# A change to a kernel

A Trainium2 kernel in Tile. Each change is traced through the code before it is run; then its result is given, and at the end why.

## The kernel

This version passes the check below. Parts that the changes do not touch are left out, as marked.

~~~python
from contextlib import ExitStack, nullcontext
import concourse.bass as bass
import concourse.tile as tile
from concourse import mybir
from concourse.bass import ts
from concourse.masks import make_identity
from concourse._compat import with_exitstack
from concourse.ap import dram_disjoint_views
F32 = mybir.dt.float32
I32 = mybir.dt.int32
AF = mybir.ActivationFunctionType
ALU = mybir.AluOpType
# ... lines 13 to 30 left out
):
    nc = tc.nc
    P = 128
    B, C, S = x.shape
    E, D, FF = w1.shape
    INNER = w_out.shape[0]
    DK = 64
    SCALE = DK ** (-0.5)
    NCC = C // P
    NT = S // P
    NH2 = S // 512
    NPAIR = INNER // P
    NFC = FF // P
    GROUPS = [list(range(B - 1))]
    R = 2
    BR = R * P
    WROW = NCC * FF + NFC * D + NFC + D
    NWB = 3
    NXB = NWB + 1
    dram = ctx.enter_context(tc.tile_pool(name="dram", bufs=1, space=bass.MemoryType.DRAM))
    const = ctx.enter_context(tc.tile_pool(name="const", bufs=1))
    one = ctx.enter_context(tc.tile_pool(name="one", bufs=1))
    two = ctx.enter_context(tc.tile_pool(name="two", bufs=2))
    four = ctx.enter_context(tc.tile_pool(name="four", bufs=4))
    expp = ctx.enter_context(tc.tile_pool(name="expp", bufs=6))
    small = ctx.enter_context(tc.tile_pool(name="small", bufs=6))
    rowp = ctx.enter_context(tc.tile_pool(name="rowp", bufs=3))
    keep = ctx.enter_context(tc.tile_pool(name="keep", bufs=8))
    ps_big = ctx.enter_context(tc.tile_pool(name="ps_big", bufs=3, space=bass.MemoryType.PSUM))
    ps_acc = ctx.enter_context(tc.tile_pool(name="ps_acc", bufs=2, space=bass.MemoryType.PSUM))
    def big(name):
        return ps_big.tile([P, 1024], F32, tag="big", name=name)
    def acc(name):
        return ps_acc.tile([P, 512], F32, tag="acc", name=name)
# ... lines 65 to 67 left out
    for _ in range(3):
# ... lines 69 to 73 left out
    wqkv = const.tile([P, NCC, 3, INNER], F32, name="wqkv")
    w_raw = one.tile([P, NCC, 3 * INNER], F32, tag="res", name="w_raw")
    next_x = two.tile([P, NCC, S], F32, tag="xT", name="xT_0")
    for cc in range(NCC):
        nc.sync.dma_start(next_x[:, cc, :], x[0, ts(cc, P), :])
        nc.sync.dma_start(w_raw[:, cc, :], w_qkv[ts(cc, P), :])
    for t in (2, 0, 1):
        for cc in range(NCC):
            copy = nc.scalar.copy if cc == 0 else nc.vector.tensor_copy
# ... lines 83 to 87 left out
    b_rows = two.tile([NPAIR, 2, P], F32, tag="xb", name="b_rows")
# ... lines 89 to 101 left out
    W_rows = two.tile([P, NCC, D], F32, tag="tr", name="W_rows")
# ... lines 103 to 107 left out
    ident = const.tile([P, P], F32, name="ident")
    make_identity(nc, ident)
    rank = const.tile([P, NT, E], F32, name="rank")
    for e in range(E):
        nc.gpsimd.memset(rank[:, :, e : e + 1], float(E - e))
# ... lines 113 to 116 left out
    NBMAX = max(2 * len(g) * S // BR + E - 1 for g in GROUPS)
# ... lines 118 to 131 left out
    before = const.tile([P, P], F32, name="before")
    nc.gpsimd.affine_select(
# ... lines 134 to 139 left out
        fill=0.0,
# ... lines 141 to 145 left out
    wbs = [const.tile([P, WROW], F32, name=f"wb_{i}") for i in range(NWB)]
    ps = acc("ps_bqk")
    for t in range(2):
        nc.tensor.transpose(ps[:, ts(t, NPAIR)], b_rows[:, t, :], ident[:NPAIR, :NPAIR])
# ... lines 150 to 154 left out
    ps = acc("ps_W")
    for ec in range(NCC):
        for dc in range(NCC):
            nc.tensor.transpose(
                ps[:, dc * D + ec * P : dc * D + (ec + 1) * P], W_rows[:, ec, ts(dc, P)], ident
            )
    WT = const.tile([P, NCC, D], F32, name="WT")
    nc.vector.tensor_copy(WT.rearrange("p dc e -> p (dc e)"), ps)
    ps = acc("ps_r")
    for dc in range(NCC):
        nc.tensor.transpose(ps[:, ts(dc, E)], r_rows[:, ts(dc, P)], ident[:E, :E])
    NG, GC = 4, P // 4
    rT = const.tile([P, NCC, GC], F32, name="rT")
    nc.vector.memset(rT, 0.0)
    nc.vector.tensor_copy(rT[:, :, :E], ps[:, : NCC * E].rearrange("p (dc e) -> p dc e", e=E))
    ps = acc("ps_b1")
    nc.tensor.transpose(ps[:, : E * NFC], b1_rows, ident[: E * NFC, : E * NFC])
    b1T = const.tile([P, E * NFC], F32, name="b1T")
    nc.vector.tensor_copy(b1T, ps[:, : E * NFC])
    NB = NT // NH2
    SQ = 32
    NQ = P // SQ
# ... lines 177 to 183 stand in the diff
            self.mv = small.tile([P, NT, 2], F32, tag="mv", name=f"mv_{name}")
            self.rstd = small.tile([P, NT], F32, tag="rstd", name=f"rstd_{name}")
        def blocks(self, first, end):
            t, mv, rstd = self.t, self.mv, self.rstd
            for i in range(first, end):
                st = small.tile(
                    [P, nc.vector.BN_STATS_DIM], F32, tag="st", name=f"st_{self.name}_{i}"
                )
                nc.vector.bn_stats(st, t[:, i, :])
                nc.vector.bn_aggr(mv[:, i, :], st)
            some = rstd[:, first:end]
            nc.vector.tensor_scalar_add(some, mv[:, first:end, 1], self.eps)
            nc.scalar.activation(some, some, AF.Sqrt)
            nc.vector.reciprocal(some, some)
            for i in range(first, end):
                written = nc.vector.tensor_scalar(
                    self.dst[:, i, :],
                    t[:, i, :],
                    mv[:, i, 0:1],
                    rstd[:, i : i + 1],
                    ALU.subtract,
                    ALU.mult,
                )
            return written
    def layer_norm(t, dst, eps, name):
        return Norm(t, dst, eps, name).blocks(0, NT)
    def to_channels(t, dst, name):
        for cc in range(NCC):
            pt = big(f"pt_{name}_{cc}")
            for i in range(NT):
                nc.tensor.transpose(pt[:, ts(i, P)], t[:, i, ts(cc, P)], ident)
            copied = nc.vector.tensor_copy(dst[:, cc, :], pt)
        return copied
    def prepare():
        zero = wbs[0][:, : 2 * D]
        with tc.issue_after(evicted[0, 0, 1].ins):
            nc.vector.memset(zero, 0.0)
        def fill(group):
            per = E * group.cap // (2 * P)
            return [
                nc.sync.dma_start(
                    group.rows.rearrange("(p c r) d -> p c (r d)", p=P, r=2)[:, c : c + 32],
                    zero.unsqueeze(1).to_broadcast([P, 32, 2 * D]),
                )
                for c in range(0, per, 32)
            ]
        first = fill(groups[0])[0]
        with tc.issue_after(first.ins):
            pack()
    def pack():
        wp = wpack.rearrange("(e p) c -> e p c", p=P)
        for dc in range(NCC):
            nc.sync.dma_start(
                wp[:, :, ts(dc, FF)], w1.rearrange("e (dc p) f -> dc e p f", p=P)[dc]
            )
        at = NCC * FF
        for fc in range(NFC):
            nc.sync.dma_start(
                wp[:, :, at + fc * D : at + (fc + 1) * D],
                w2.rearrange("e (fc p) d -> fc e p d", p=P)[fc],
            )
        at += NFC * D
        nc.sync.dma_start(
            wpack.rearrange("(e p) c -> p e c", p=P)[:, :, at : at + NFC],
            b1T.rearrange("p (e fc) -> p e fc", fc=NFC),
        )
        at += NFC
# ... lines 251 to 262 left out
    def project(b, xT, g, t, scalar=False):
        pq = big(f"pqk_{b}_{g}_{t}")
        dst = two.tile([P, S], F32, tag=f"qk{t}", name=f"qk{t}_{b}_{g}")
# ... lines 266 to 278 left out
    def project_pair(b, xT, g):
        pq = big(f"pqk_{b}_{g}")
        dsts, left = [], []
        for t in range(2):
            dst = two.tile([P, S], F32, tag=f"qk{t}", name=f"qk{t}_{b}_{g}")
# ... lines 284 to 298 left out
    class Begin:
        def __init__(self, b, xT):
            self.b, self.xT = b, xT
            self.v = None
            self.qks = [[]]
            self.todo = list(range(NT))
# ... lines 305 to 340 left out
    def nothing(*_):
        pass
    def load_squares(b):
        xs = one.tile([P, C // SQ, NH2, P], F32, tag="xa", name=f"xs_{b}")
# ... lines 345 to 349 left out
    def residual(b, xs):
        t1 = one.tile([P, NT, C], F32, tag="t1", name=f"t1_{b}")
# ... lines 352 to 358 left out
    def layer0(b, xT, begun, routing, xs):
        v, qks = begun.v, begun.qks
        array = None
        res = one.tile([P, NPAIR, S], F32, tag="res", name=f"res_{b}")
        steps = [(g, j) for g in range(NPAIR) for j in range(NT)]
        LAG = 2
        PROJECT = [(0, 3), *((g, 1) for g in range(1, NPAIR - 1))]
        seconds, turned = {}, {}
# ... lines 367 to 419 left out
        def divide(at):
            g, j = steps[at]
            rs = small.tile([P, 2], F32, tag="rs", name=f"rs_{b}_{g}_{j}")
# ... lines 423 to 431 left out
        def gather_values(at, turn):
# ... lines 433 to 437 left out
            for half in range(2):
                keys = ts(half, DK)
                n = (half + turn) % 2
                for h in range(2):
# ... lines 442 to 448 left out
                    if h == 0 and (j > 0 or turn > 0):
                        tc.add_manual_dep(mm.ins, past[1 - half].ins.name, BEHIND)
                turned[half] = relay.nop()
                tc.add_manual_dep(turned[half].ins, mm.ins.name, BEHIND)
# ... lines 453 to 457 left out
            if j == NT - 1:
                copied = [nc.scalar.copy(res[:, g, ts(n, 512)], po[n]) for n in range(NH2)]
            return mm
        last = len(steps) - 1
        def share(behind=None):
            try:
                return routing.send(behind)
            except StopIteration:
                return None
        for at in range(last + LAG + 1):
            g, j = steps[min(at, last)]
            early = at > LAG and j == 1 and (g, j) not in PROJECT
            if at <= last:
                with tc.issue_after(counted.ins) if counted else nullcontext():
                    score(at, 0, 0)
            if 0 < at <= last + 1:
                with tc.issue_after(counted.ins) if counted else nullcontext():
# ... lines 475 to 477 left out
            if at >= LAG:
                with tc.issue_after(counted.ins) if counted else nullcontext():
                    gather_values(at - LAG, 0)
                counted = None
            if at <= last:
                with tc.issue_after(seconds[1].ins) if 1 in seconds else nullcontext():
# ... lines 484 to 489 left out
                with tc.issue_after(seconds[0].ins):
                    ahead = divide(at - 1) if at > 0 else seconds[0]
                with tc.issue_after(ahead.ins):
                    first_max(at, 1)
            elif at == last + 1:
                divide(last)
# ... lines 496 to 500 left out
            if early:
                with tc.issue_after(copied[0].ins), tc.issue_after(copied[1].ins):
                    soften(at, 0)
            if at <= last and (g, j) in PROJECT:
                with tc.issue_after(firsts[at, 1].ins), tc.issue_after(array.ins):
# ... lines 506 to 508 left out
                if (g, j) == PROJECT[-1]:
                    with tc.issue_after(firsts[at, 1].ins):
                        t1 = residual(b, xs)
                if g == 0:
                    with tc.issue_after(mm.ins), tc.issue_after(firsts[at, 1].ins):
                        counted = share(pq)
                if b == B - 1 and (g, j) == PROJECT[-1]:
                    with tc.issue_after(firsts[at, 1].ins):
                        plan(groups[0])
            elif at <= last and (g, j) > PROJECT[1]:
                share(firsts[at, 1])
        for _ in routing:
            pass
        for i in range(NT):
            pr = acc(f"pr_{b}_{i}")
            for g in range(NPAIR):
                nc.tensor.matmul(
                    pr[:, :C], own(res[:, g, :], i), wo[:, g, :], start=(g == 0), stop=(g == NPAIR - 1)
# ... lines 527 to 533 stand in the diff
        nT = one.tile([P, NCC, S], F32, tag="nT", name=f"nT_{b}")
        to_channels(n1, nT, f"n1_{b}")
        fill("normed 1")
        xa = one.tile([P, NCC, S], F32, tag="xa", name=f"xa_{b}")
        for ec in range(NCC):
            px = big(f"px_{b}_{ec}")
            for dc in range(NCC):
                for n in range(NH2):
                    nc.tensor.matmul(
                        px[:, ts(n, 512)],
                        WT[:, dc, ts(ec, P)],
                        nT[:, dc, ts(n, 512)],
                        start=(dc == 0),
                        stop=(dc == NCC - 1),
                    )
            tick(("xa", ec), nc.vector.tensor_copy(xa[:, ec, :], px))
        t2 = t1
        def scores(i):
            psc = big(f"ps1_{b}_{i}")
            for ec in range(NCC):
                for n in range(NH2):
                    nc.tensor.matmul(
                        psc[:, ts(n, 512)],
                        xa[:, ec, ts(i, P)],
                        nT[:, ec, ts(n, 512)],
                        start=(ec == 0),
                        stop=(ec == NCC - 1),
                    )
            nmax = small.tile([P, 1], F32, tag="nmax", name=f"nmax_{b}_{i}")
            tick(("max", i), nc.vector.tensor_reduce(nmax, psc, AX.X, ALU.max, negate=True))
            ex = expp.tile([P, 1024], F32, tag="exps", name=f"ex1_{b}_{i}")
            ssum = small.tile([P, 1], F32, tag="ssum", name=f"ssum_{b}_{i}")
            nc.scalar.activation(ex, psc, AF.Exp, bias=nmax, scale=1.0, accum_out=ssum)
            return ex, ssum
        def turn(i, ex):
            sq = expp.tile([P, S], F32, tag="exps", name=f"sq_{b}_{i}")
            nc.vector.transpose(sq, ex)
            aT = expp.tile([P, S], F32, tag="exps", name=f"aT_{b}_{i}")
            to = aT.rearrange("p (m a q) -> p a m q", a=NQ, q=SQ)
            since = sq.rearrange("p (m k q) -> p k m q", k=NQ, q=SQ)
            for a in range(NQ):
                for k in range(NQ):
                    move = nc.sync.dma_start if (a + k) % 2 else nc.scalar.copy
                    move(to[ts(k, SQ), a], since[ts(a, SQ), k])
            return [aT[:, ts(m, P)] for m in range(NT)]
        def turn_now(i, ex):
            pt = big(f"pa_{b}_{i}")
            for m in range(NT):
                nc.tensor.transpose(pt[:, ts(m, P)], ex[:, ts(m, P)], ident)
            aT = two.tile([P, S], F32, tag="tr", name=f"aT_{b}_{i}")
# ... lines 584 to 590 stand in the diff
                    py[:, :D], aT[m], n1[:, m, :], start=(m == 0), stop=(m == NT - 1)
# ... lines 592 to 605 stand in the diff
            if i == 2:
                first, ex, ssum = pending.pop(0)
                mix(first, turn_now(first, ex), ssum)
            elif i > 2:
                mix(*pending.pop(0))
        fill("last weights")
        (last, ex, ssum) = pending.pop()
        ex = turn_now(last, ex)
        mix(*pending.pop())
        mix(last, ex, ssum)
# ... lines 616 to 622 stand in the diff
                    pl[ts(g, GC), :n],
                    rT[:, dc, :],
                    nT[:, dc, ts(g, n)],
                    start=(dc == 0),
                    stop=(dc == NCC - 1),
                )
        lT = two.tile([P, n], F32, tag="hb", name=f"lT_{b}")
# ... lines 630 to 640 stand in the diff
        l = tmp("g_l")
        nc.vector.tensor_copy(
            l.rearrange("p (g j) e -> p j g e", g=NG),
            pt[:, :n].rearrange("p (j g e) -> p j g e", g=NG, e=GC)[:, :, :, :E],
        )
        m = col("g_m")
        nc.vector.tensor_reduce(m, l, AX.X, ALU.max)
        p = tmp("g_p")
        nc.vector.tensor_sub(p, l, bcast(m, E))
        nc.scalar.activation(p, p, AF.Exp)
        yield
        z = col("g_z")
        nc.vector.tensor_reduce(z, p, AX.X, ALU.add)
        nc.vector.reciprocal(z, z)
        nc.vector.tensor_mul(p, p, bcast(z, E))
        def first_of_max(src, tag):
            top, best = col(f"{tag}_top"), col(f"{tag}_best")
# ... lines 658 to 664 stand in the diff
        top1, hot1 = first_of_max(p, "g_1")
        rest = tmp("g_rest")
        nc.vector.scalar_tensor_tensor(rest, hot1, -2.0, p, ALU.mult, ALU.add)
        top2, hot2 = first_of_max(rest, "g_2")
        total = col("g_total")
# ... lines 670 to 676 stand in the diff
    class Group:
        def __init__(self, n, items):
            self.n, self.items = n, items
            self.cap = len(items) * S
            self.nb = 2 * self.cap // BR + E - 1
            self.rows = dram.tile([E * self.cap, D], F32, name=f"rows_{n}")
            self.views = dram_disjoint_views(self.rows, 2 * NT * len(items))
            self.y = dram.tile([self.nb * BR, D], F32, name=f"y_{n}")
            self.sums = [dram.tile([P, NT, D], F32, name=f"sums_{b}") for b in items]
# ... lines 686 to 701 stand in the diff
        return n2, nT, l
    def dispatch(b, n2, l, group):
        gate, hots = yield from gates(b, l)
        def tmp(tag):
            return small.tile([P, NT, E], F32, tag=tag, name=f"{tag}_{b}", bufs=1)
        both = tmp("d_both")
        nc.vector.tensor_add(both, hots[0], hots[1])
        pcn, others = yield
        flat = both.rearrange("p i e -> p (i e)")
        for at, what in enumerate((before, ones)):
            counted = nc.tensor.matmul(
                pcn[:, ts(at, NT * E)], what, flat, start=True, stop=True
            )
            for ins in others:
                tc.declare_no_dep(counted.ins, ins, reason="the other bank")
        cn = small.tile([P, 2, NT, E], F32, tag="d_cn", name=f"d_cn_{b}", bufs=1)
        nc.vector.tensor_copy(cn.rearrange("p t i e -> p (t i e)"), pcn[:, : 2 * NT * E])
        yield counted
        per = small.tile([P, E, NT], F32, tag="d_per", name=f"d_per_{b}", bufs=1)
        nc.vector.tensor_copy(per, cn[:, 1].rearrange("p i e -> p e i"))
        upto = small.tile([P, E, NT], F32, tag="d_upto", name=f"d_upto_{b}", bufs=1)
        nc.vector.tensor_tensor_scan(
# ... lines 724 to 727 left out
            ALU.mult,
            ALU.add,
        )
        rows = tmp("d_rows")
        nc.vector.tensor_sub(rows.rearrange("p i e -> p e i"), upto, per)
        nc.vector.tensor_add(rows, rows, cn[:, 0])
        counts = keep.tile([P, E], F32, tag="counts", name=f"counts_{b}")
        if group.counts is None:
            nc.vector.tensor_copy(counts, upto[:, :, NT - 1])
        else:
            nc.vector.tensor_add(
                rows, rows, group.counts.unsqueeze(1).to_broadcast([P, NT, E])
# ... lines 740 to 744 left out
        for k in range(2):
            hot = hots[k]
            sel = tmp("d_sel")
            nc.vector.tensor_mul(sel, hot, rows)
            row = keep.tile([P, NT], F32, tag=f"row{k}", name=f"row{k}_{b}")
            nc.vector.tensor_reduce(row, sel, AX.X, ALU.add)
            nc.vector.tensor_mul(sel, hot, e_iota.unsqueeze(1).to_broadcast([P, NT, E]))
            exp = keep.tile([P, NT], F32, tag=f"exp{k}", name=f"exp{k}_{b}")
            nc.vector.tensor_reduce(exp, sel, AX.X, ALU.add)
            to = small.tile([P, NT], F32, tag="d_to", name=f"d_to_{b}_{k}", bufs=2)
            nc.vector.scalar_tensor_tensor(to, exp, float(group.cap), row, ALU.mult, ALU.add)
            kept.append((row, exp))
            at = small.tile([P, NT], I32, tag=f"d_at{k}", name=f"d_at{k}_{b}", bufs=1)
            nc.vector.tensor_copy(at, to)
            ats.append(at)
        group.kept[b] = gate, kept
        for k in range(2):
            for i in range(NT):
                behind = yield
                view = group.views[2 * (NT * group.items.index(b) + i) + k]
                scatter = nc.gpsimd.indirect_dma_start(
                    out=view[:, :],
                    out_offset=bass.IndirectOffsetOnAxis(ap=ats[k][:, i : i + 1], axis=0),
                    in_=n2[:, i, :],
                    in_offset=None,
                )
                if behind is not None:
                    tc.add_manual_dep(scatter.ins, behind.ins.name, BEHIND)
    def plan(group):
        n, nb, cap = group.n, group.nb, group.cap
        counts = group.counts
        steps = cap // BR
        def tmp(tag, shape, dtype=F32):
            return small.tile([P, *shape], dtype, tag=tag, name=f"{tag}_{n}", bufs=1)
# ... lines 779 to 787 left out
        blocks = tmp("p_blocks", [E])
# ... lines 789 to 794 left out
        of = b_iota[:, :nb].unsqueeze(2).to_broadcast([P, nb, E])
# ... lines 796 to 819 left out
        same = tmp("p_same", [nb])
# ... lines 821 to 830 left out
    def places(group):
        first = group.first
        for b in group.items:
            gate, kept = group.kept[b]
            ats = []
            for k, (row, exp) in enumerate(kept):
                hot = small.tile([P, NT, E], F32, tag="d_sel", name=f"p_hot_{b}_{k}", bufs=1)
# ... lines 838 to 853 left out
    def experts(group):
# ... lines 855 to 857 left out
        def fetch(b):
            wb = wbs_x[b % NXB]
# ... lines 860 to 867 left out
            xr = rowp.tile([P, R, D], F32, tag="xr", name=f"xr_{n}_{b}")
# ... lines 869 to 874 left out
            px = big(f"px_{n}_{b}")
            for dc in range(NCC):
                for r in range(R):
                    nc.tensor.transpose(px[:, ts(dc * R + r, P)], xr[:, r, ts(dc, P)], ident)
            xb = two.tile([P, NCC, BR], F32, tag="xb", name=f"xb_{n}_{b}")
            nc.vector.tensor_copy(xb.rearrange("p c t -> p (c t)"), px[:, : NCC * BR])
            return xb
        def hidden(b, xb):
            wb = wbs_x[b % NXB]
            ph = big(f"ph_{n}_{b}")
            for fc in range(NFC):
                for dc in range(NCC):
                    nc.tensor.matmul(
                        ph[:, ts(fc, BR)],
                        wb[:, dc * FF + fc * P : dc * FF + (fc + 1) * P],
                        xb[:, dc, :],
                        start=(dc == 0),
                        stop=(dc == NCC - 1),
                    )
            hT = two.tile([P, NFC, BR], F32, tag=f"qk{b % 2}", name=f"hb_{n}_{b}")
            at = NCC * FF + NFC * D
            for fc in range(NFC):
                nc.scalar.activation(
                    hT[:, fc, :],
                    ph[:, ts(fc, BR)],
                    AF.Gelu,
                    bias=wb[:, at + fc : at + fc + 1],
                    scale=1.0,
                )
            return hT
        def collect(b, hT):
            wb = wbs_x[b % NXB]
            py = acc(f"pe_{n}_{b}")
            at = NCC * FF
            for r in range(R):
                for fc in range(NFC):
                    nc.tensor.matmul(
                        py[:, ts(r, D)],
                        hT[:, fc, ts(r, P)],
                        wb[:, at + fc * D : at + (fc + 1) * D],
                        start=(fc == 0),
                        stop=(fc == NFC - 1),
                    )
            at += NFC * D + NFC
            yb = two.tile([P, R, D], F32, tag="yb", name=f"yb_{n}_{b}")
            added = nc.vector.tensor_add(
                yb,
                py.rearrange("p (r d) -> p r d", d=D),
                wb[:, at : at + D].unsqueeze(1).to_broadcast([P, R, D]),
            )
            nc.sync.dma_start(group.y[ts(b, BR), :].rearrange("(p r) d -> p r d", r=R), yb)
            if b == NXB:
                with tc.issue_after(added.ins):
                    places(group)
        rows, hiddens = {}, {}
        for b in range(group.nb + 2):
            if b - 1 in rows:
                hiddens[b - 1] = hidden(b - 1, rows.pop(b - 1))
            if b < group.nb:
# ... lines 934 to 955 stand in the diff
            self.units = [(b, i) for b in group.items for i in range(NT)]
            self.yks = [
                two.tile([P, self.SLOTS // 2, 2, D], F32, tag="xT", name=f"yk_{n}")
                for n in range(2)
            ]
            self.sent, self.added = 0, 0
            self.pairs, self.totals = [], []
            self.whole = []
        def slot(self, at):
            return self.yks[at // (self.SLOTS // 2) % 2][:, at % (self.SLOTS // 2)]
        def load(self, n):
            b = self.group.items[n]
            if n % 2 == 0:
                self.pair = one.tile(
                    [P, 2, NT, D], F32, tag=("v", "res")[n // 2 % 2], name=f"o_{b}"
                )
            self.totals.append(self.pair[:, n % 2])
# ... lines 973 to 981 stand in the diff
                ins = nc.gpsimd.indirect_dma_start(
                    out=self.slot(at)[:, k, :],
                    out_offset=None,
                    in_=self.group.y[:, :],
                    in_offset=bass.IndirectOffsetOnAxis(
                        ap=self.group.kept[b][1][k][:, i : i + 1], axis=0
                    ),
                )
                if behind is not None:
# ... lines 991 to 999 stand in the diff
            gate = self.group.kept[b][0]
            total = self.totals[n]
            for k in range(2):
                nc.vector.scalar_tensor_tensor(
                    total[:, i, :],
                    self.slot(at)[:, k, :],
                    gate[:, k, i : i + 1],
                    total[:, i, :],
                    ALU.mult,
                    ALU.add,
# ... lines 1010 to 1012 left out
            if i == NT - 1:
                self.whole += [(b, total, n) for n in range(NH2)]
        def begin(self):
            self.load(0)
            for _ in range(2):
                self.gather()
        def tick(self, place, behind=None):
            added, sent, stored = self.PLACES.get(place, (0, 0, 0))
            if added:
                with tc.issue_after(behind.ins):
                    for _ in range(added):
                        self.add()
            for _ in range(sent):
                self.gather(behind)
            for _ in range(stored):
                if self.whole:
                    b, total, n = self.whole.pop(0)
                    store(b, total, n)
    def store(b, total, n):
        oT = two.tile([P, D // SQ, P], F32, tag="qk1", name=f"oT_{b}_{n}")
        nc.vector.transpose(
            oT.rearrange("p g (t i) -> p i g t", i=NB),
            total[:, ts(n, NB), :].rearrange("p i (g c) -> p i g c", c=SQ),
        )
        dst = out[b].rearrange("(g c) (n a k) -> n a c g k", c=SQ, n=NH2, a=NQ)
# ... lines 1038 to 1046 stand in the diff
            )
            nc.sync.dma_start(
# ... lines 1049 to 1099 stand in the diff
                    ph[:, ts(fc, 512)],
                    AF.Gelu,
                    bias=b1T[:, e * NFC + fc : e * NFC + fc + 1],
# ... lines 1103 to 1112 stand in the diff
                            py[:, ts(j, D)],
                            hT[:, fc, ts(i + j, P)],
                            wb[:, NCC * FF + fc * D : NCC * FF + (fc + 1) * D],
                            start=(fc == 0),
# ... lines 1117 to 1145 stand in the diff
    prepare()
    routing = (nothing(_) for _ in ())
    for b in range(B):
        xT = next_x
        if b + 1 < B:
            next_x = load_x(b + 1)
        if b > 0:
            xs = load_squares(b)
        t1 = layer0(b, xT, begun, routing, xs)
        if b + 1 < B:
            begun = Begin(b + 1, next_x)
            t2 = attend(b, t1, begun.at)
            n2, _, l = normed(b, t2, begun.at)
# ... lines 1159 to 1176 stand in the diff
    "L0_conv_w_qkv",
    "L0_conv_b_qkv",
    "L0_conv_w_out",
    "L0_conv_b_out",
    "L1_attn_W",
    "L1_ffn_router_w",
    "L1_ffn_w1",
# ... lines 1184 to 1187 left out
def kernel(**inputs):
# ... lines 1189 to 1192 left out
    shape = inputs["x"].shape
    flat = (shape[0], shape[1], shape[2] * shape[3])
    arrays, args = {}, []
    for name in _INS:
        a = _np.ascontiguousarray(inputs[name])
        if name == "x":
            a = a.reshape(flat)
        arrays[f"in_{name}_dram"] = a
        args.append(
            nc.dram_tensor(
                f"in_{name}_dram", a.shape, mybir.dt.from_np(a.dtype), kind="ExternalInput"
            ).ap()
        )
    args.append(nc.dram_tensor("out_0_dram", flat, F32, kind="ExternalOutput").ap())
# ... lines 1207 to 1209 left out
    return r.results[0]["out_0_dram"].reshape(shape)
~~~

## The check

Each version is built for the chip and then run in the instruction-level simulator with its race detector on. The run must end, and the outputs must be finite and agree with the reference within bounds. A version can fail by a data race, a semaphore race, a deadlock, NaN or inf, wrong values, a read of memory that it has not written, or a refusal by the build. The simulator fills memory that was never written with NaN and refuses most reads of bytes that still belong to an earlier tile. Tile gives a tile its slot at its first write; tiles of one tag take their slots in the order in which the code first writes them, while other ready work may be reordered; a deadlock over slots is found when the kernel is built.

## Change 1, to the kernel above

~~~diff
--- before.py
+++ after.py
@@ -177,7 +177,7 @@
     def own(t, i):
         return t.rearrange("c (n p i) -> c n i p", n=NH2, i=NB)[:, i // NB, i % NB, :]
     def bcast(t, n):
-        return t.unsqueeze(2).to_broadcast([P, NT, n])
+        return t.unsqueeze(2).to_broadcast([P, t.shape[1], n])
     class Norm:
         def __init__(self, t, dst, eps, name):
             self.t, self.dst, self.eps, self.name = t, dst, eps, name
@@ -527,7 +527,7 @@
                 )
             nc.vector.tensor_add(t1[:, i, :], pr[:, :C], t1[:, i, :])
         return t1
-    def attend(b, t1, fill, tick=nothing):
+    def attend(b, t1, fill, tick=nothing, after=nothing):
         n1 = one.tile([P, NT, D], F32, tag="n", name=f"n1_{b}")
         layer_norm(t1, n1, 1e-5, f"a{b}")
         fill("norm 1")
@@ -584,7 +584,8 @@
             nc.vector.tensor_copy(aT, pt)
             return [aT[:, ts(m, P)] for m in range(NT)]
         def mix(i, aT, ssum):
-            ahead = fill("last products") if i == NT - 1 else None
+            if i == NT - 1:
+                fill("last products")
             py = acc(f"py_{b}_{i}")
             for m in range(NT):
                 nc.tensor.matmul(
@@ -592,14 +593,15 @@
                 )
             rs = small.tile([P, 1], F32, tag="rs1", name=f"rs1_{b}_{i}")
             nc.vector.reciprocal(rs, ssum)
-            with tc.issue_after(ahead.ins) if ahead else nullcontext():
-                mixed = nc.vector.scalar_tensor_tensor(
-                    t2[:, i, :], py[:, :D], rs, t1[:, i, :], ALU.mult, ALU.add
-                )
+            mixed = nc.vector.scalar_tensor_tensor(
+                t2[:, i, :], py[:, :D], rs, t1[:, i, :], ALU.mult, ALU.add
+            )
             tick(("mixed", i), mixed)
+            after("mixed", i)
         pending = []
         for i in range(NT):
             ex, ssum = scores(i)
+            after("scores", i)
             if 0 < i < NT - 1:
                 ex = turn(i, ex)
             pending.append((i, ex, ssum))
@@ -616,7 +618,7 @@
         return t2
     def logits(b, nT):
         pl = acc(f"pl_{b}")
-        n = S // NG
+        n = nT.shape[2] // NG
         for dc in range(NCC):
             for g in range(NG):
                 nc.tensor.matmul(
@@ -630,11 +632,12 @@
         nc.scalar.copy(lT, pl[:, :n])
         return lT
     def gates(b, lT):
+        n = lT.shape[1]
+        nt = NG * n // P
         def tmp(tag):
-            return small.tile([P, NT, E], F32, tag=tag, name=f"{tag}_{b}", bufs=1)
+            return small.tile([P, nt, E], F32, tag=tag, name=f"{tag}_{b}", bufs=1)
         def col(tag):
-            return small.tile([P, NT], F32, tag=tag, name=f"{tag}_{b}", bufs=1)
-        n = S // NG
+            return small.tile([P, nt], F32, tag=tag, name=f"{tag}_{b}", bufs=1)
         pt = acc(f"plT_{b}")
         for j in range(n // P):
             nc.tensor.transpose(pt[:, ts(j, P)], lT[:, ts(j, P)], ident)
@@ -658,7 +661,7 @@
             hot = tmp(f"{tag}_hot")
             nc.vector.tensor_reduce(top, src, AX.X, ALU.max)
             nc.vector.tensor_tensor(hot, src, bcast(top, E), ALU.is_equal)
-            nc.vector.tensor_mul(hot, hot, rank)
+            nc.vector.tensor_mul(hot, hot, rank[:, :nt])
             nc.vector.tensor_reduce(best, hot, AX.X, ALU.max)
             nc.vector.tensor_tensor(hot, hot, bcast(best, E), ALU.is_equal)
             return top, hot
@@ -670,7 +673,7 @@
         nc.vector.tensor_add(total, top1, top2)
         nc.vector.tensor_scalar_max(total, total, 1e-12)
         nc.vector.reciprocal(total, total)
-        gate = keep.tile([P, 2, NT], F32, tag="gate", name=f"gate_{b}")
+        gate = keep.tile([P, 2, nt], F32, tag="gate", name=f"gate_{b}")
         nc.vector.tensor_mul(gate[:, 0], top1, total)
         nc.vector.tensor_mul(gate[:, 1], top2, total)
         return gate, (hot1, hot2)
@@ -686,16 +689,12 @@
             self.counts = None
             self.kept = {}
     groups = [Group(n, items) for n, items in enumerate(GROUPS)]
-    def normed(b, t2, fill, tick=nothing, norm=None):
-        if norm is None:
-            n2 = one.tile([P, NT, D], F32, tag="n", name=f"n2_{b}")
-            tick("normed", layer_norm(t2, n2, 1e-5, f"f{b}"))
-        else:
-            n2 = norm.dst
-            tick("normed", norm.blocks(NT - 1, NT))
+    def normed(b, t2, fill):
+        n2 = one.tile([P, NT, D], F32, tag="n", name=f"n2_{b}")
+        layer_norm(t2, n2, 1e-5, f"f{b}")
         fill("norm 2")
         nT = one.tile([P, NCC, S], F32, tag="nT", name=f"n2T_{b}")
-        tick("turned", to_channels(n2, nT, f"n2_{b}"))
+        to_channels(n2, nT, f"n2_{b}")
         nc.gpsimd.tensor_add(t2, t2, n2)
         fill("normed 2")
         l = logits(b, nT)
@@ -934,22 +933,17 @@
                 rows[b] = fetch(b)
             if b - 2 in hiddens:
                 collect(b - 2, hiddens.pop(b - 2))
+            yield b
     class Results:
         SLOTS = 8
         PLACES = {
-            **{("xa", ec): (0, 1, 0) for ec in range(2)},
-            ("max", 0): (0, 1, 0),
-            **{("max", i): (0, 1, 0) for i in range(1, 8)},
-            ("mixed", 0): (4, 2, 0),
-            **{("mixed", i): (3, 2, 1 if i > 2 else 0) for i in range(1, 7)},
-            "gates": (3, 3, 0),
-            ("dense", 0): (1, 3, 2),
-            ("dense", 1): (3, 2, 0),
-            **{("dense", k): (3 - k % 2, 3 - k % 2, 1) for k in range(2, 10)},
-            ("dense", 10): (3, 2, 1),
-            ("dense", 11): (2, 0, 1),
-            ("dense", 12): (3, 0, 2),
-            ("dense", 13): (0, 0, 2),
+            **{("max", i): (0, 2, 0) for i in range(3, 6)},
+            **{("max", i): (0, 1, 0) for i in range(6, 8)},
+            **{("mixed", i): (2, 2, 0) for i in range(1, 3)},
+            **{("mixed", i): (1, 1, 1) for i in range(3, 7)},
+            **{("gates", n): (1, 1, 1) for n in range(2)},
+            **{("dense", k): (4, 4, 1) for k in range(0, 10)},
+            **{("dense", k): (2, 2, 1) for k in range(10, 16)},
         }
         def __init__(self, group):
             self.group = group
@@ -973,9 +967,8 @@
             nc.sync.dma_start(self.totals[n], self.group.sums[n])
         def gather(self, behind=None):
             at = self.sent
-            if at == len(self.units):
+            if at == min(len(self.units), self.added + self.SLOTS):
                 return
-            assert at < self.added + self.SLOTS
             self.sent += 1
             b, i = self.units[at]
             for k in range(2):
@@ -991,9 +984,8 @@
                     tc.add_manual_dep(ins.ins, behind.ins.name, BEHIND)
         def add(self):
             at = self.added
-            if at == len(self.units):
+            if at == min(len(self.units), self.sent):
                 return
-            assert at < self.sent
             self.added += 1
             b, i = self.units[at]
             n = at // NT
@@ -1038,9 +1030,32 @@
         for a in range(NQ):
             queue = nc.scalar if b == B - 1 and a % 2 else nc.sync
             queue.dma_start(dst[n, a], oT[ts(a, SQ)])
-    def dense(b, t2, norm, tick):
-        def weights(e):
-            wb = wbs[e % NWB]
+    class Dense:
+        HALF = NT // NH2
+        def __init__(self, b, t2, tick):
+            self.b, self.t2, self.tick = b, t2, tick
+            forth = [(0, e) for e in range(E)]
+            self.steps = forth + [(1, e) for e in reversed(range(E))]
+            self.wb = {s: wbs[s % NWB] for s in range(E)}
+            self.next = {s: s + NWB for s in range(E - NWB)}
+            for s in range(E, 2 * E):
+                back = 2 * E - 1 - s
+                if s < E + NWB:
+                    self.wb[s] = self.wb[back]
+                else:
+                    self.wb[s] = self.wb[s - NWB]
+                    self.next[s - NWB] = s
+            self.b2_rows = two.tile([E, D], F32, tag="xb", name="b2_rows")
+            nc.sync.dma_start(self.b2_rows, b2)
+            for s in range(NWB):
+                self.weights(s)
+            flat = wqkv.rearrange("p c t i -> p (c t i)")
+            self.n2 = flat[:, : NT * D].rearrange("p (i d) -> p i d", d=D)
+            self.norms = Norm(t2, self.n2, 1e-5, f"f{b}")
+            self.nT, self.all_gates, self.l = {}, {}, {}
+            self.at, self.pending = 0, None
+        def weights(self, s):
+            wb, e = self.wb[s], self.steps[s][1]
             nc.sync.dma_start(
                 wb[:, : NCC * FF].rearrange("p (dc f) -> p dc f", f=FF),
                 w1[e].rearrange("(dc p) f -> p dc f", p=P),
@@ -1049,51 +1064,67 @@
                 wb[:, NCC * FF : NCC * FF + NFC * D].rearrange("p (fc d) -> p fc d", d=D),
                 w2[e].rearrange("(fc p) d -> p fc d", p=P),
             )
-        b2_rows = two.tile([E, D], F32, tag="xb", name="b2_rows")
-        nc.sync.dma_start(b2_rows, b2)
-        for e in range(NWB):
-            weights(e)
-        _, nT, l = normed(b, t2, tick, tick, norm)
-        routing = gates(b, l)
-        while True:
-            try:
-                next(routing)
-            except StopIteration as end:
-                gate, hots = end.value
-                break
-        all_gates = small.tile([P, NT, E], F32, tag="d_both", name=f"all_gates_{b}", bufs=1)
-        second = small.tile([P, NT, E], F32, tag="d_rows", name=f"second_{b}", bufs=1)
-        nc.vector.tensor_mul(all_gates, hots[0], bcast(gate[:, 0], E))
-        nc.vector.tensor_mul(second, hots[1], bcast(gate[:, 1], E))
-        tick("gates", nc.vector.tensor_add(all_gates, all_gates, second))
-        def biases():
-            pg = big(f"pg_{b}")
-            for i in range(NT):
-                nc.tensor.transpose(pg[:E, ts(i, P)], all_gates[:, i, :], ident)
-            gT = two.tile([E, S], F32, tag="tr", name=f"gT_{b}")
-            nc.scalar.copy(gT, pg[:E, :])
-            for i in range(0, NT, 2):
-                pb = acc(f"pb_{b}_{i}")
-                for j in range(2):
-                    nc.tensor.matmul(
-                        pb[:, ts(j, D)], gT[:, ts(i + j, P)], b2_rows, start=True, stop=True
+        def norm(self, n):
+            self.norms.blocks(n * self.HALF, (n + 1) * self.HALF)
+        def turned(self, n):
+            pt = big(f"pt_n2_{n}")
+            for cc in range(NCC):
+                for i in range(self.HALF):
+                    nc.tensor.transpose(
+                        pt[:, ts(cc * self.HALF + i, P)],
+                        self.n2[:, n * self.HALF + i, ts(cc, P)],
+                        ident,
                     )
-                nc.vector.tensor_add(
-                    t2[:, i : i + 2, :], t2[:, i : i + 2, :], pb.rearrange("p (j d) -> p j d", d=D)
-                )
-        def hidden(e, n):
-            wb = wbs[e % NWB]
-            ph = big(f"pdh_{e}_{n}")
+            pool, tag = ((two, "tr"), (one, "nT"))[n]
+            nT = pool.tile([P, NCC, 512], F32, tag=tag, name=f"n2T_{n}")
+            nc.vector.tensor_copy(nT.rearrange("p c t -> p (c t)"), pt)
+            half = slice(n * self.HALF, (n + 1) * self.HALF)
+            nc.gpsimd.tensor_add(self.t2[:, half], self.t2[:, half], self.n2[:, half])
+            self.nT[n] = nT
+            self.l[n] = logits(f"{self.b}_{n}", nT)
+        def gates(self, n):
+            routing = gates(f"{self.b}_{n}", self.l.pop(n))
+            while True:
+                try:
+                    next(routing)
+                except StopIteration as end:
+                    gate, hots = end.value
+                    break
+            shape = [P, self.HALF, E]
+            both = small.tile(shape, F32, tag=("d_both", "d_cn")[n], name=f"all_gates_{n}", bufs=1)
+            second = small.tile(shape, F32, tag="d_rows", name=f"second_{n}", bufs=1)
+            nc.vector.tensor_mul(both, hots[0], bcast(gate[:, 0], E))
+            nc.vector.tensor_mul(second, hots[1], bcast(gate[:, 1], E))
+            done = nc.vector.tensor_add(both, both, second)
+            self.all_gates[n] = both
+            self.tick(("gates", n), done)
+        def biases(self, n):
+            pg = big(f"pg_{n}")
+            for i in range(self.HALF):
+                nc.tensor.transpose(pg[:E, ts(i, P)], self.all_gates[n][:, i, :], ident)
+            gT = two.tile([E, 512], F32, tag="xb", name=f"gT_{n}")
+            nc.scalar.copy(gT, pg[:E, :512])
+            pb = big(f"pb_{n}")
+            for i in range(self.HALF):
+                nc.tensor.matmul(
+                    pb[:, ts(i, D)], gT[:, ts(i, P)], self.b2_rows, start=True, stop=True
+                )
+            half = self.t2[:, n * self.HALF : (n + 1) * self.HALF].rearrange("p i d -> p (i d)")
+            nc.vector.tensor_add(half, half, pb)
+        def hidden(self, s):
+            n, e = self.steps[s]
+            wb = self.wb[s]
+            ph = big(f"pdh_{s}")
             for fc in range(NFC):
                 for dc in range(NCC):
                     nc.tensor.matmul(
                         ph[:, ts(fc, 512)],
                         wb[:, dc * FF + fc * P : dc * FF + (fc + 1) * P],
-                        nT[:, dc, ts(n, 512)],
+                        self.nT[n][:, dc],
                         start=(dc == 0),
                         stop=(dc == NCC - 1),
                     )
-            hT = two.tile([P, NFC, 512], F32, tag="qk0", name=f"dh_{e}_{n}")
+            hT = two.tile([P, NFC, 512], F32, tag="qk0", name=f"dh_{s}")
             for fc in range(NFC):
                 nc.scalar.activation(
                     hT[:, fc, :],
@@ -1103,10 +1134,11 @@
                     scale=1.0,
                 )
             return hT
-        def collect(e, n, hT):
-            wb = wbs[e % NWB]
-            for i in range(0, NT // NH2, 2):
-                py = acc(f"pdy_{e}_{n}_{i}")
+        def collect(self, s, hT):
+            n, e = self.steps[s]
+            wb, t2 = self.wb[s], self.t2
+            for i in range(0, self.HALF, 2):
+                py = acc(f"pdy_{s}_{i}")
                 for j in range(2):
                     for fc in range(NFC):
                         nc.tensor.matmul(
@@ -1117,29 +1149,28 @@
                             stop=(fc == NFC - 1),
                         )
                 for j in range(2):
-                    block = n * (NT // NH2) + i + j
+                    block = n * self.HALF + i + j
                     added = nc.vector.scalar_tensor_tensor(
                         t2[:, block, :],
                         py[:, ts(j, D)],
-                        all_gates[:, block, e : e + 1],
+                        self.all_gates[n][:, i + j, e : e + 1],
                         t2[:, block, :],
                         ALU.mult,
                         ALU.add,
                     )
-            tick(("dense", e * NH2 + n), added)
-            if n == NH2 - 1 and e + NWB < E:
-                weights(e + NWB)
-            if e == E - 1:
-                store(b, t2, n)
-        pending = None
-        for at, (e, n) in enumerate((e, n) for e in range(E) for n in range(NH2)):
-            now = (e, n, hidden(e, n))
-            if at == 2:
-                biases()
-            if pending is not None:
-                collect(*pending)
-            pending = now
-        collect(*pending)
+            self.tick(("dense", s), added)
+            if s in self.next:
+                self.weights(self.next[s])
+            if s % E == E - 1:
+                store(self.b, t2, n)
+        def step(self):
+            now = None
+            if self.at < len(self.steps):
+                now = self.at, self.hidden(self.at)
+            if self.pending is not None:
+                self.collect(*self.pending)
+            self.pending = now
+            self.at += 1
     begun = Begin(0, next_x)
     begun.all()
     xs = load_squares(0)
@@ -1159,18 +1190,37 @@
             nc.sync.dma_start(groups[0].sums[b], t2)
             routing = dispatch(b, n2, l, groups[0])
             continue
-        experts(groups[0])
+        blocks = experts(groups[0])
+        for _ in range(groups[0].nb + 2 - 2):
+            next(blocks)
         others = Results(groups[0])
-        others.begin()
-        norm = None
-        def fill(place):
-            nonlocal norm
-            others.tick(place)
-            if place == "last products":
-                norm = Norm(t1, one.tile([P, NT, D], F32, tag="xa", name=f"n2_{b}"), 1e-5, f"f{b}")
-                return norm.blocks(0, NT - 1)
-        t2 = attend(b, t1, fill, others.tick)
-        dense(b, t2, norm, others.tick)
+        last = Dense(b, t1, others.tick)
+        def after(what, i):
+            if what == "scores" and i in (1, 2):
+                next(blocks)
+                if i == 2:
+                    assert next(blocks, None) is None
+                    others.begin()
+            elif (what, i) == ("mixed", 3):
+                last.norm(0)
+            elif (what, i) == ("mixed", 4):
+                last.turned(0)
+            elif (what, i) == ("mixed", 5):
+                last.gates(0)
+                last.step()
+            elif (what, i) == ("mixed", 6):
+                last.step()
+        attend(b, t1, nothing, others.tick, after)
+        last.norm(1)
+        last.biases(0)
+        last.step()
+        last.turned(1)
+        last.step()
+        last.gates(1)
+        last.step()
+        last.biases(1)
+        while last.pending is not None:
+            last.step()
         assert others.added == len(others.units) and not others.whole
 _INS = [
     "x",
~~~

### Trace

1. The hunks in order.
- `bcast` takes its middle extent from `t.shape[1]`.
- `attend` gains `after` and drops the issue edge behind `ahead`.
- `logits` and `gates` take sizes from `nT` and `lT`. `rank` is sliced, and the keep tag `gate` may hold four columns.
- `normed` loses `norm` and `tick`.
- `experts` becomes a generator.
- `PLACES` is rewritten, and `gather` and `add` return early where they asserted.
- `dense` becomes class `Dense`: `n2` in `wqkv`, `nT` in tags `tr` and `nT`, `gT` in `xb`, gates in `d_both` and `d_cn`, weights forth and back, `pb` in a `big` tile.
- The driver interleaves blocks, attention and dense steps.

2. Constants. The old places give 54 gathers, and `begin` gives 2, so 56 units: 7 items of `NT` = 8, and B = 8. E = 8 from the old `dense` keys. `ph[:, ts(fc, 512)]` in a 1024-wide tile allows NFC = 2. D = 256 and NCC = 2. `cap` = 7168 and BR = 256, so `nb` = 56 + 7 = 63.

3. Generator count. `range(groups[0].nb + 2 - 2)` advances 63 times, b = 0..62. `scores` 1 advances b = 63: `hidden(62)`, `collect(61)`. `scores` 2 advances b = 64: `collect(62)`. The next call is exhausted, so the assertion holds. `others.begin()` follows, so each gather from `group.y` comes after all stores to it in code order, and Tile orders them.

4. Do the dense weights overwrite expert weights still needed? `Dense.__init__` runs `self.weights(s)` for s = 0, 1, 2 into `wbs[0..2]` before blocks 61 and 62 finish. Those use `wbs_x[61 % 4]` = index 1 and `wbs_x[62 % 4]` = index 2. The definition of `wbs_x` is left out. With `NXB = NWB + 1` it most plausibly holds the three `wbs` and one more, so at least one of the two is overwritten. `collect(61)` and `hidden(62)` then read dense weights: finite and ordered, but wrong for the block.

5. Does anyone read those rows? The block count in use is the sum over experts of ceil(count / 256). The 14336 rows fill 56 blocks, and padding adds 0 to 7. Row block 61 is in use only if padding adds at least 6, and 62 only at 7. With spread-out remainders that happens in about 121 of 5040 cases. If used blocks are packed from the front, as the bound `2 * cap // BR + E - 1` suggests, the bad rows of `y` are very likely never gathered. The lines that place the blocks are left out. Biases at columns from 1024 up are not overwritten, so the unused rows stay finite. This is a data-dependent risk, not a certain fault.

6. Results schedule, as (added, sent).
- `begin`: (0,2). max 3: 4. mixed 1: (2,6). max 4: 8. mixed 2: (4,10). max 5: 12. mixed 3: (5,13).
- max 6 returns, as 13 = 5 + 8. mixed 4: (6,14). mixed 5: (7,15). gates 0: (8,16), two halves queued, one stored. mixed 6: (9,17), the other stored.
- dense 0: (13,21). dense 1: (17,25). dense 2: (21,29). gates 1: (22,30). dense 3: (26,34). dense 4: (30,38).
- dense 5 to 8: 34, 38, 42, 46 added. dense 9: (50,56). dense 10, 11, 12: 52, 54, 56.
- The last two halves leave at dense 12 and 13. The final assertion holds. `slot(at)` is reused only after `added` passes it.

7. Pair tiles in `v` and `res`. Item 1 finishes at dense 1 and is stored by dense 2, before item 3 is under way. Item 3 finishes at dense 5 and is stored by dense 6, before item 5 begins at dense 7. The load trigger is left out, but one item of lookahead fits with no wait cycle.

8. Weight buffers in `Dense`. s = 0..7 use `wbs[s % 3]`, with `next` {0:3, 1:4, 2:5, 3:6, 4:7}. s = 8, 9, 10 reuse buffers 1, 0, 2, which hold experts 7, 6, 5, exactly their `steps`. `next` then has 8:11 to 12:15. `weights(self.next[s])` follows `collect(s)`, and `hidden(s + 1)` has another buffer except at s = 7 and 8, where the same expert is wanted and no load occurs.

9. Is the half-size gate legal? `n` = 512 // 4 = 128 and `nt` = 4. Group g covers token block g, so `(g j)` with j = 1 gives the right blocks. `rank[:, :nt]` matches. `turned` writes `cc * 4 + i`, the layout `nT[:, dc, ts(g, n)]` reads.

10. Slots.
- `tr`: `aT_0` is finished at mix 0. `n2T_0` lives through step 7, leaving the second slot for `aT_7`.
- `nT`: `n2T_1` is written after `attend`, when scores have ended.
- `xb`: `b2_rows` stays live, `xb_62` ends at `scores` 1, `gT_0` takes that slot and ends at `biases(0)`. `gT_1` needs a slot while `b2_rows` is live. A fixed rotation would cycle here, but slots come from a free pool, so `gT_0`'s slot serves.
- `gate` has nine tiles for 8 slots. `gate_7_0` is dead after `gates(0)`, so `gate_7_1` finds room.
- `qk0` holds two `dh` tiles at most, after `hb_62` is read at `scores` 2.
- `d_both` keeps half 0's gates through step 7, and half 1 uses `d_cn`.

11. `wqkv` as `n2`: the last projection is in `layer0` of b = 7, and experts end at `scores` 2, while `norm(0)` comes at mixed 3. 2048 floats fit, since `w_raw` in the `res` tag and four-way pairs imply 3072.

12. Aliasing of `t1`. At mixed 3, blocks 0..3 are final. `gpsimd.tensor_add` on half 0 touches SBUF only. Later mixes touch blocks 4..7. `biases(0)` precedes the store at s = 7, and `biases(1)` precedes the one at s = 15. Half 1's gates come before `collect(8)`.

13. PSUM. `pb` is two banks, and each 256-column product is a single start/stop matmul. The Trainium skill's PSUM page says a start clears the bank's bits and not its data, so the neighbour's columns stand. The vector add has one PSUM input, which is legal. Pools stay at 3·2 + 2 = 8 banks.

14. Weighing. Counts, slots and shapes close. The riskiest access is the early `self.weights(s)` over `wbs` before `hidden(62)` and `collect(61)`. It gives wrong rows only in trailing blocks that are seldom occupied, and that bound is what most likely keeps the output right. The forecast is a pass, with wrong values as the main alternative.

Verdict before the run: it passes the check (chance of passing: 80 in 100).

### Result

The version passed the check. It also gave the right result on a Trainium2 chip.

## Why change 1 passed

A near version deadlocked:

~~~text
DeadlockException: Deadlock detected!
Tile o_6_18887 (needed by I-18888, InstDMACopy from kernel.py::967) is waiting for a slot of tag 'res' of pool 'one' (bufs=1); all of that tag's slots are held by o_2_18320.
Tile o_4_18627 (needed by I-18628, InstDMACopy from kernel.py::967) is waiting for a slot of tag 'v' of pool 'one' (bufs=1); all of that tag's slots are held by o_0_17817.
Tile n2_7_17669 (needed by I-18088, InstTensorScalarPtr from kernel.py::199) is waiting for a slot of tag 'xa' of pool 'one' (bufs=1); all of that tag's slots are held by xa_7_17731.
If the tiles on a line above must be live at the same time, raise bufs= for their tag or give some of them another tag.
[cut]
~~~

From that version to this one:

~~~diff
--- before.py
+++ after.py
@@ -1050,5 +1050,6 @@
             for s in range(NWB):
                 self.weights(s)
-            self.n2 = one.tile([P, NT, D], F32, tag="xa", name=f"n2_{b}")
+            flat = wqkv.rearrange("p c t i -> p (c t i)")
+            self.n2 = flat[:, : NT * D].rearrange("p (i d) -> p i d", d=D)
             self.norms = Norm(t2, self.n2, 1e-5, f"f{b}")
             self.nT, self.all_gates, self.l = {}, {}, {}
~~~

The easiest place to break is the home of half 0's normalised rows. `last.norm(0)` runs after `mixed` 3, which falls in trip i = 5 of `attend`. `scores(6)` and `scores(7)` still read `xa[:, ec, ts(i, P)]` after it. The near version put `n2` in tag `xa` of `one` (bufs=1). Its message shows that `n2_7_17669`, needed by I-18088, waits for the slot held by `xa_7_17731`.

The cycle likely closes through PSUM. `turned(0)`, after `mixed` 4 in trip i = 6, first-writes `pt_n2_0` of tag `big` from `n2`. That comes before the `big` tile of `scores(7)`. So `xa_7` is not released until `scores(7)`, which is behind `pt_n2_0`, which needs `n2`. The message is cut and does not print this edge. The waits of `o_4` and `o_6` are likely consequences.

The deciding rule is the check's: a tile gets its slot at first write, and one tag's first writes keep code order. This version takes no slot: `self.n2 = flat[:, : NT * D]...` is a view of the `const` tile `wqkv`, whose last printed projections are in `layer0` of b = 7, before `attend`. Tile orders the overlap, and the run ends.

The trace in hindsight. The forecast was right. Step 11 meets the deciding place, but only asks whether `wqkv` is free and large enough; no step asks what a pool slot would cost while `xa` is live. Step 8 is false: "except at s = 7 and 8, where the same expert is wanted and no load occurs". Only s = 7 is an exception: `wb[7]` and `wb[8]` are both `wbs[1]`, `wb[9]` is `wbs[0]`, and `next` holds 8:11, so a load follows `collect(8)`. Step 2 takes E = 8 from the old `dense` keys, but those stop at 13 and give only E of at least 7; it is the new keys, which run to 15 in steps of one expert and half, that point to 8. Step 11's 3072 is a guess; `INNER` is not printed. Steps 4, 5 and 14 rest on the left-out `wbs_x` and block placement; step 7 on the left-out load trigger. The pass settles the slot and results order. The early `weights(s)` doubt stays in this version: nothing printed shows whether the inputs that were run fill the trailing blocks.

To carry over. When a change interleaves a later stage into a loop, check that each tile it first-writes does not take a bufs=1 tag whose holder later trips still read. Also follow any tile of a shared PSUM tag that those later trips need behind it.
